# Moving the per-unit copy of roped heads into the query/key buffers from the sync DMA queue to the scalar engine's queue

A Trainium2 kernel in raw Bass, reviewed for correctness before it was run.

## The reference

~~~python
import numpy as np
import jax
import jax.numpy as jnp
def _softmax(x, axis=-1):
    return jax.nn.softmax(x, axis=axis)
def _gelu(x):
    return jax.nn.gelu(x, approximate=True)
def _silu(x):
    return jax.nn.silu(x)
def _sigmoid(x):
    return jax.nn.sigmoid(x)
def _layernorm(x, axis=-1, eps=1e-05):
    m = jnp.mean(x, axis=axis, keepdims=True)
    v = jnp.var(x, axis=axis, keepdims=True)
    return (x - m) / jnp.sqrt(v + eps)
def _scatter_add(tgt, idx, src, axis=0):
    return tgt.at[idx].add(src)
def _segment_sum(src, seg, n):
    return jax.ops.segment_sum(src, seg, n)
kernel_name = 'mk_prb_d1_jaxref_r8_8e6943'
def setup_inputs(seed: int=0):
    np.random.seed(seed)
    _w = jnp.asarray
    def _L0_attn_setup():
        import jax, jax.numpy as jnp
        import numpy as np
        N_HEADS = 16
        HEAD_DIM = 64
        ROPE_THETA = 10000.0
        def _rope_cos_sin(seq_len, dim, theta):
            inv_freq = 1.0 / theta ** (jnp.arange(0, dim, 2, dtype=jnp.float32) / dim)
            pos = jnp.arange(seq_len, dtype=jnp.float32)
            freqs = pos[:, None] * inv_freq[None, :]
            emb = jnp.concatenate([freqs, freqs], axis=-1)
            return (jnp.cos(emb), jnp.sin(emb))
        def _rotate_half(x):
            d = x.shape[-1] // 2
            return jnp.concatenate([-x[..., d:], x[..., :d]], axis=-1)
        key = jax.random.key(seed)
        ks = jax.random.split(key, 6)
        B, S, D_MODEL, LATENT = (1, 512, 128, 64)
        q_dim = N_HEADS * HEAD_DIM
        sd = lambda fan_in: 1.0 / np.sqrt(fan_in)
        return {'x': jax.random.normal(ks[0], (B, S, D_MODEL), jnp.float32), 'wq': jax.random.normal(ks[1], (q_dim, D_MODEL), jnp.float32) * sd(D_MODEL), 'w_kv_down': jax.random.normal(ks[2], (LATENT, D_MODEL), jnp.float32) * sd(D_MODEL), 'w_k_up': jax.random.normal(ks[3], (q_dim, LATENT), jnp.float32) * sd(LATENT), 'w_v_up': jax.random.normal(ks[4], (q_dim, LATENT), jnp.float32) * sd(LATENT), 'wo': jax.random.normal(ks[5], (D_MODEL, q_dim), jnp.float32) * sd(q_dim)}
    _L0_attn_in = _L0_attn_setup()
    def _L0_ffn_setup():
        import jax, jax.numpy as jnp
        import numpy as np
        TOP_K = 4
        N_GROUP = 4
        TOPK_GROUP = 2
        ROUTED_SCALING = 2.5
        def _route(x, gate_weight):
            scores = jax.nn.sigmoid(x @ gate_weight.T)
            T, E = scores.shape
            gs = E // N_GROUP
            top2, _ = jax.lax.top_k(scores.reshape(T, N_GROUP, gs), 2)
            group_scores = top2.sum(-1)
            _, gidx = jax.lax.top_k(group_scores, TOPK_GROUP)
            gmask = jax.nn.one_hot(gidx, N_GROUP, dtype=jnp.float32).sum(1)
            smask = jnp.repeat(gmask, gs, axis=1) > 0.5
            masked = jnp.where(smask, scores, 0.0)
            topk_idx = jax.lax.top_k(masked, TOP_K)[1]
            topk_w = jnp.take_along_axis(scores, topk_idx, axis=1)
            topk_w = topk_w / (topk_w.sum(-1, keepdims=True) + 1e-20)
            topk_w = topk_w * ROUTED_SCALING
            combine = jnp.zeros((T, E), jnp.float32).at[jnp.arange(T)[:, None], topk_idx].add(topk_w)
            return combine
        key = jax.random.key(seed)
        ks = jax.random.split(key, 6)
        B, S, H = (2, 128, 128)
        E, I, Is = (16, 64, 256)
        g = lambda k, shape, scale: jax.random.normal(k, shape, dtype=jnp.float32) * scale
        return {'hidden_states': g(ks[0], (B, S, H), 1.0), 'gate_weight': g(ks[1], (E, H), 0.02), 'expert_up': g(ks[2], (E, H, I), 0.02), 'expert_down': g(ks[3], (E, I, H), 0.02), 'shared_up': g(ks[4], (H, Is), 0.02), 'shared_down': g(ks[5], (Is, H), 0.02)}
    _L0_ffn_in = _L0_ffn_setup()
    _d = {'L0_attn_x': _L0_attn_in['x'], 'L0_attn_wq': _L0_attn_in['wq'], 'L0_attn_w_kv_down': _L0_attn_in['w_kv_down'], 'L0_attn_w_k_up': _L0_attn_in['w_k_up'], 'L0_attn_w_v_up': _L0_attn_in['w_v_up'], 'L0_attn_wo': _L0_attn_in['wo'], 'L0_ffn_gate_weight': _L0_ffn_in['gate_weight'], 'L0_ffn_expert_up': _L0_ffn_in['expert_up'], 'L0_ffn_expert_down': _L0_ffn_in['expert_down'], 'L0_ffn_shared_up': _L0_ffn_in['shared_up'], 'L0_ffn_shared_down': _L0_ffn_in['shared_down']}
    _x0 = _d['L0_attn_x']
    _d['L0_attn_x'] = jax.random.normal(jax.random.fold_in(jax.random.key(seed), 1), (2, 1024, 128), dtype=_x0.dtype)
    del _x0
    return _d
def reference(L0_attn_x, L0_attn_wq, L0_attn_w_kv_down, L0_attn_w_k_up, L0_attn_w_v_up, L0_attn_wo, L0_ffn_gate_weight, L0_ffn_expert_up, L0_ffn_expert_down, L0_ffn_shared_up, L0_ffn_shared_down):
    def _L0_attn_ref(x, wq, w_kv_down, w_k_up, w_v_up, wo):
        import jax, jax.numpy as jnp
        import numpy as np
        N_HEADS = 16
        HEAD_DIM = 64
        ROPE_THETA = 10000.0
        def _rope_cos_sin(seq_len, dim, theta):
            inv_freq = 1.0 / theta ** (jnp.arange(0, dim, 2, dtype=jnp.float32) / dim)
            pos = jnp.arange(seq_len, dtype=jnp.float32)
            freqs = pos[:, None] * inv_freq[None, :]
            emb = jnp.concatenate([freqs, freqs], axis=-1)
            return (jnp.cos(emb), jnp.sin(emb))
        def _rotate_half(x):
            d = x.shape[-1] // 2
            return jnp.concatenate([-x[..., d:], x[..., :d]], axis=-1)
        B, S, _ = x.shape
        H, D = (N_HEADS, HEAD_DIM)
        q = jnp.einsum('bsd,qd->bsq', x, wq).reshape(B, S, H, D).transpose(0, 2, 1, 3)
        kv_latent = jnp.einsum('bsd,ld->bsl', x, w_kv_down)
        k = jnp.einsum('bsl,ql->bsq', kv_latent, w_k_up).reshape(B, S, H, D).transpose(0, 2, 1, 3)
        v = jnp.einsum('bsl,ql->bsq', kv_latent, w_v_up).reshape(B, S, H, D).transpose(0, 2, 1, 3)
        cos, sin = _rope_cos_sin(S, D, ROPE_THETA)
        cos = cos[None, None]
        sin = sin[None, None]
        q = q * cos + _rotate_half(q) * sin
        k = k * cos + _rotate_half(k) * sin
        scores = jnp.einsum('bhsd,bhtd->bhst', q, k) / jnp.sqrt(jnp.float32(D))
        causal = jnp.triu(jnp.full((S, S), -jnp.inf, dtype=jnp.float32), k=1)
        scores = scores + causal[None, None]
        probs = jax.nn.softmax(scores.astype(jnp.float32), axis=-1).astype(q.dtype)
        out = jnp.einsum('bhst,bhtd->bhsd', probs, v)
        out = out.transpose(0, 2, 1, 3).reshape(B, S, H * D)
        return jnp.einsum('bsq,dq->bsd', out, wo)
    def _L0_ffn_ref(hidden_states, gate_weight, expert_up, expert_down, shared_up, shared_down):
        import jax, jax.numpy as jnp
        import numpy as np
        TOP_K = 4
        N_GROUP = 4
        TOPK_GROUP = 2
        ROUTED_SCALING = 2.5
        def _route(x, gate_weight):
            scores = jax.nn.sigmoid(x @ gate_weight.T)
            T, E = scores.shape
            gs = E // N_GROUP
            top2, _ = jax.lax.top_k(scores.reshape(T, N_GROUP, gs), 2)
            group_scores = top2.sum(-1)
            _, gidx = jax.lax.top_k(group_scores, TOPK_GROUP)
            gmask = jax.nn.one_hot(gidx, N_GROUP, dtype=jnp.float32).sum(1)
            smask = jnp.repeat(gmask, gs, axis=1) > 0.5
            masked = jnp.where(smask, scores, 0.0)
            topk_idx = jax.lax.top_k(masked, TOP_K)[1]
            topk_w = jnp.take_along_axis(scores, topk_idx, axis=1)
            topk_w = topk_w / (topk_w.sum(-1, keepdims=True) + 1e-20)
            topk_w = topk_w * ROUTED_SCALING
            combine = jnp.zeros((T, E), jnp.float32).at[jnp.arange(T)[:, None], topk_idx].add(topk_w)
            return combine
        B, S, H = hidden_states.shape
        x = hidden_states.reshape(-1, H)
        combine = _route(x.astype(jnp.float32), gate_weight)
        up = jnp.einsum('th,ehi->eti', x, expert_up)
        down = jnp.einsum('eti,eih->eth', jax.nn.silu(up), expert_down)
        moe_out = jnp.einsum('te,eth->th', combine, down)
        shared = jax.nn.silu(x @ shared_up) @ shared_down
        return (moe_out + shared).reshape(B, S, H)
    x = L0_attn_x
    xn = _layernorm(x, axis=-1)
    x = x + _L0_attn_ref(xn, L0_attn_wq, L0_attn_w_kv_down, L0_attn_w_k_up, L0_attn_w_v_up, L0_attn_wo) + _L0_ffn_ref(xn, L0_ffn_gate_weight, L0_ffn_expert_up, L0_ffn_expert_down, L0_ffn_shared_up, L0_ffn_shared_down)
    return x
_drawn_inputs = setup_inputs
def setup_inputs(seed=0):
    import zlib
    import numpy as np
    out = dict(_drawn_inputs(seed))
    spreads = {}
    factors = {}
    for name, (base, spread) in spreads.items():
        noise = np.random.default_rng([zlib.crc32(name.encode()), seed]).standard_normal(out[name].shape)
        drawn = base * np.exp(spread * noise) if base else spread * noise
        out[name] = jnp.asarray(drawn.astype(out[name].dtype))
    for name, factor in factors.items():
        out[name] = (out[name] * factor).astype(out[name].dtype)
    return out
~~~

## The kernel before

This version passed the check below.

Parts that the change does not touch are left out, as marked.

~~~python
from contextlib import ExitStack
import numpy as np
import concourse.bass as bass
from concourse import mybir
f32 = mybir.dt.float32
f32r = mybir.dt.float32r
bf16 = mybir.dt.bfloat16
ALU = mybir.AluOpType
ACT = mybir.ActivationFunctionType
AX = mybir.AxisListType
P = 128
B, S, D = 2, 1024, 128
HEADS, HD, LAT = 16, 64, 64
TILES = B * S // P
QB = S // P
QUADS = HEADS // 4
UNITS = B * QUADS
HALF = HD // 2
E, EI, SI = 16, 64, 256
CH = (E * EI + SI) // P
ECH = E * EI // P
GROUPS, TOPG, TOPK = 4, 2, 4
SCALING = 2.5
EPS = 1e-5
TB = 512
LONG, SHORT = [7, 6, 5, 4], [0, 1, 2, 3]
RING = 8
LAG = 4
SLOTS = LAG + 1
PAIRS = 2
GRPS = 4 * PAIRS * UNITS
FAST = 5
SLOW = 4
def unit_of(k):
    return k // 8
def pair_of(k):
# ... lines 37 to 41 left out
QW = S // 4
PIECES = 8
EARLY = [6, 5]
LATER = sum(EARLY)
def early_pieces(w, k):
    return [sum(EARLY[:w]) + k] if k < EARLY[w] else []
def pieces_at(k):
    return [k + LATER] if 0 <= k < PIECES * UNITS - LATER else []
def quarter(e):
    return slice(e % 4 * QW, e % 4 * QW + QW)
def rope_bank(e):
    return 6 + e % 2 if e < LATER else 7
PAD = E // 2
BLOCKS = B * S // TB
PASSES, PASS_CH, DOWN_LAG = B * S // (2 * TB), 2 * ECH, 2
STACK = 16 * 4
SWAPS = 16 * 16
def block_kernel(nc, x, wq, w_down, w_kup, w_vup, wo, gate, e_up, e_down, s_up, s_down,
                 c_rope, c_ident, c_mask, c_sel, c_lower, out):
    ctx = ExitStack()
    with ctx:
        def sb(name, shape, dt, into=ctx):
            return into.enter_context(nc.sbuf_tensor(name, shape, dt))
        def sem(name):
            return ctx.enter_context(nc.semaphore(name))
# ... lines 67 to 81 left out
        roped0 = sb("roped0", [P, 2, 2, S], f32)
        qk = [sb(f"qk{p}", [P, 2, S], f32) for p in range(PAIRS)]
        first = ExitStack()
        with first:
            xn = sb("xn", [P, TILES, P], f32, first)
            wq_raw = sb("wq_raw", [P, 2 * QUADS, D], f32, first)
            wo_raw = sb("wo_raw", [P, HEADS // 2, P], f32, first)
        roped = [roped0, sb("roped1", [P, 2, 2, S], f32)]
        early = ExitStack()
        with early:
# ... lines 92 to 100 left out
            lower = sb("lower", [P, E, E], f32, early)
            mask_raw = sb("mask_raw", [P, P], f32, early)
            gate_raw = sb("gate_raw", [E, D], f32, early)
            tokenT = sb("tokenT", [P, LAT + E], f32, early)
            wd_raw = sb("wd_raw", [P, D], f32, early)
            wdT = sb("wdT", [P, P], f32, early)
            stats = sb("stats", [P, TILES, 6], f32, early)
            mv = sb("mv", [P, TILES, 2], f32, early)
            std = sb("std", [P, 4, TILES], f32, early)
            route = sb("route", [P, 8, TILES * E], f32, early)
            hid = sb("hid", [P, ECH, TB], f32, early)
            up = sb("up", [P, CH * P], f32, early)
            down = sb("down", [P, CH, P], f32, early)
            sel = sb("sel", [P, ECH, P], bf16, early)
            cT = sb("cT", [P, B * S], bf16, early)
        prob_l = [[sb(f"prob_l{s}{a}", [P, S], f32) for a in range(2)] for s in range(2)]
        prob_s = [[sb(f"prob_s{s}{a}", [P, TB], f32) for a in range(2)] for s in range(2)]
        zig = [sb(f"zig{s}", [P, 4, 2, 2, FAST, 32], f32) for s in range(2)]
        fastT = [sb(f"fastT{s}", [P, 4, 2, 2, FAST, 32], f32) for s in range(2)]
        slowT = [sb(f"slowT{s}", [P, 2, SLOW, P], f32) for s in range(SLOTS)]
        oT = [sb(f"oT{s}", [P, 2 * P], f32) for s in range(2)]
        scaled = [sb(f"scaled{s}", [P, 2, 2, P], f32) for s in range(2)]
        ps = ctx.enter_context(nc.psum_tensor("ps", [P, 8, TB], f32))
        def long_ps(a):
            return ps[:, 2 * a:2 * a + 2, :].rearrange("p a n -> p (a n)")
        def row_ps(k, r):
            width = blocks_of(k, r) * P
            return long_ps(r)[:, 0:width] if r < 2 else ps[:, r - 2, 0:width]
        def row_sb(k, r):
            return (prob_l if r < 2 else prob_s)[k % 2][r % 2][:, 0:blocks_of(k, r) * P]
        def slow_blocks(k):
            return [(0, kb) for kb in range(FAST, blocks_of(k, 0))] + [(2, kb) for kb in range(blocks_of(k, 2))]
        def halves(bank, t):
            return ps[:, bank, :].rearrange("p (g h t j) -> p t g h j", g=2, h=4, t=2)[:, t]
        def quad_rows(weights, t):
            return weights.rearrange("p (g t) (h j) -> p t g h j", t=2, h=4)[:, t]
        in_ident, in_consts, in_small, in_wq, in_wk, in_wv, in_rope, in_exp = map(
            sem, "in_ident in_consts in_small in_wq in_wk in_wv in_rope in_exp".split())
        in_x = [sem("in_x0"), sem("in_x1")]
        zeroed, ln_var, ln_std, ln_done, dve_own = map(sem, "zeroed ln_var ln_std ln_done dve_own".split())
        wk_twice, consts_cast, first_pe, first_act, first_dve = map(
            sem, "wk_twice consts_cast first_pe first_act first_dve".split())
        comb_done, combT_pe, combT_done = map(sem, "comb_done combT_pe combT_done".split())
        up_pe, silu_act, gated, down_pe, added, shared_up, shared_act, shared_down, shared_out_done = map(
            sem, "up_pe silu_act gated down_pe added shared_up shared_act shared_down shared_out_done".split())
        long_done, short_done, max_done, exp_done, rden_done = map(
            sem, "long_done short_done max_done exp_done rden_done".split())
        slow_pe, slow_act, zig_done, pv_done, o_done, proj_pe, scaled_done, ad_done = map(
            sem, "slow_pe slow_act zig_done pv_done o_done proj_pe scaled_done ad_done".split())
        rope_pe, rope_dve, rot_done, stored = map(sem, "rope_pe rope_dve rot_done stored".split())
        in_fast = [sem("in_fast0"), sem("in_fast1")]
        in_qk = [sem("in_qk0"), sem("in_qk1")]
        block = ctx.enter_context(nc.Block())
        @block.sync
        def _(sp):
            x_tiles = x.rearrange("b (i p) d -> p (b i) d", p=P)
            for half in range(2):
                tiles = slice(QB * half, QB * half + QB)
                sp.dma_start(acc[:, tiles, :], x_tiles[:, tiles, :]).then_inc(in_x[half], 16)
            sp.dma_start(wk_raw[:, :, 0, :], w_kup.rearrange("(c p) l -> p c l", p=P)).then_inc(in_wk, 16)
            sp.dma_start(lower[:], c_lower).then_inc(in_consts, 16)
            sp.dma_start(mask_raw[:], c_mask).then_inc(in_consts, 16)
            sp.dma_start(sel_raw[:], c_sel).then_inc(in_consts, 16)
            sp.dma_start(down[:, 0:ECH, :], e_down.rearrange("(c f) i h -> (f i) c h", f=2)).then_inc(in_exp, 16)
            sp.dma_start(down[:, ECH:, :], s_down.rearrange("(c p) h -> p c h", p=P)).then_inc(in_exp, 16)
            sp.dma_start(up[:, E * EI:], s_up).then_inc(in_exp, 16)
            sp.dma_start(up[:, 0:E * EI].rearrange("p (e i) -> p e i", i=EI),
                         e_up.rearrange("e h i -> h e i")).then_inc(in_exp, 16)
            sp.dma_start(rope[:], c_rope).then_inc(in_rope, 16)
            def stack(n, p):
                for a in range(2):
                    for t in range(2):
                        head, at = 2 * p + a, HD * a + HALF * t
                        sp.dma_start(qk[p][at:at + HALF, :, :],
                                     roped[n % 2][HALF * head:HALF * head + HALF, :, t, :]).then_inc(in_qk[p], 16)
            def exchange(j):
                s = j % 2
                sp.wait_ge(zig_done, 4 * j + 4)
                if j >= 2:
                    sp.wait_ge(pv_done, 2 * (j - 1))
                for turn_ in range(4):
                    for qi in range(4):
                        ki = (qi + turn_) % 4
                        sp.dma_start(fastT[s][32 * ki:32 * ki + 32, qi],
                                     zig[s][32 * qi:32 * qi + 32, ki]).then_inc(in_fast[s], 16)
            sp.wait_ge(rot_done, PIECES)
            for p in range(PAIRS):
                stack(0, p)
            out_tiles = out.rearrange("b (i p) d -> p (b i) d", p=P)
            for k in range(-1, GRPS):
                n = unit_of(k + 3)
                if (k + 3) % 8 == 0 and 1 <= n < UNITS:
                    sp.wait_ge(rot_done, PIECES * (n + 1))
                    stack(n, 0)
                n = unit_of(k + 1)
                if (k + 1) % 8 == 0 and 1 <= n < UNITS:
                    sp.wait_ge(short_done, 2 * 8 * n)
                    stack(n, 1)
                if k >= 0 and k % 2:
                    exchange(k // 2)
                if k == GRPS // 2 + LAG + 3:
                    sp.wait_ge(ad_done, GRPS)
                    sp.dma_start(out_tiles[:, 0:QB, :], acc[:, 0:QB, :]).then_inc(stored, 16)
            sp.wait_ge(ad_done, 2 * GRPS)
            sp.dma_start(out_tiles[:, QB:, :], acc[:, QB:, :]).then_inc(stored, 16)
            sp.wait_ge(stored, 32)
        @block.tensor
        def _(pe):
            def done(ins):
                ins.then_inc(first_pe, 1)
            pe.wait_ge(in_ident, 16)
            pe.wait_ge(in_small, 16 * 3)
            nc.tensor.transpose(ps[:, 0, 0:P], wd_raw[:], ident[:])
            done(nc.tensor.transpose(ps[:, 0, P:P + E], gate_raw[:], ident[0:E, 0:E]))
            pe.wait_ge(in_wq, 16)
            for half in range(2):
                for c in range(4):
                    last = nc.tensor.transpose(ps[:, 1 + half, c * P:(c + 1) * P], wq_raw[:, 4 * half + c, :], ident[:])
                done(last)
            pe.wait_ge(wk_twice, 1)
            for half in range(2):
                for c in range(4):
                    last = nc.tensor.transpose(ps[:, 3 + half, c * P:(c + 1) * P],
                                               wk_raw[:, 4 * half + c, :, :].rearrange("p a l -> p (a l)"), ident[:])
                done(last)
            for b, bank in enumerate((7, 0, 1, 2)):
                pe.wait_ge(ln_done, 4 * (b + 1))
                if b:
                    pe.wait_ge(first_act, b)
                for c in range(4):
                    last = nc.tensor.transpose(ps[:, bank, c * P:(c + 1) * P], xn[:, 4 * b + c, :], ident[:])
                done(last)
            pe.wait_ge(first_act, 9)
            pe.wait_ge(first_dve, 2)
            for i in range(TILES):
                last = nc.tensor.matmul(ps[:, 3 + i // 4, i % 4 * (LAT + E):(i % 4 + 1) * (LAT + E)],
                                        xT[:, i * P:(i + 1) * P], tokenT[:], start=True, stop=True)
            done(last)
            for c, bank in enumerate((7, 0, 1, 2)):
                done(nc.tensor.matmul(ps[:, bank, :], wdT[:], xT[:, c * TB:(c + 1) * TB], start=True, stop=True))
            pe.wait_ge(first_act, 11)
            pe.wait_ge(in_wv, 16 * 2)
            for half in range(2):
                for c in range(4):
                    last = nc.tensor.transpose(ps[:, 5 + half, c * P:(c + 1) * P], wo_raw[:, 4 * half + c, :], ident[:])
                done(last)
            for half in range(2):
                pe.wait_ge(first_act, 16 + half)
                for c in range(4):
                    for a in range(2):
                        rows = slice(HD * a, HD * a + HD)
                        last = nc.tensor.matmul(ps[rows, 3 + half, c * P:(c + 1) * P], wv_raw[rows, 4 * half + c, :],
                                                woT[rows, 4 * half + c, :], start=True, stop=True)
                done(last)
            def rotary(e):
                n, z = e // PIECES, e % PIECES
                tokens = bass.ds(n // QUADS * S + z % 4 * QW, QW)
                for t in range(2):
                    to = ps[:, rope_bank(e), t * QW:(t + 1) * QW]
                    w = 2 * (n % QUADS) + t
                    if z < 4:
                        last = nc.tensor.matmul(to, wqT[:, w, :], xT[:, tokens], start=True, stop=True)
                    else:
                        nc.tensor.matmul(to, wkT[:, w, 0, :], lT[:, tokens], start=True, stop=False)
                        last = nc.tensor.matmul(to, wkT[:, w, 1, :], lT[:, tokens], start=False, stop=True)
                last.then_inc(rope_pe, 1)
            pe.wait_ge(in_exp, 64)
            for b in range(BLOCKS + 1):
                for c in range(CH - ECH):
                    if b == BLOCKS:
                        break
                    if b == 0:
                        pe.wait_ge(first_act, 17)
                    else:
                        pe.wait_ge(shared_act, 2 * b + c - 1)
                    nc.tensor.matmul(ps[:, 5 + c, :], up[:, (ECH + c) * P:(ECH + c + 1) * P],
                                     xT[:, b * TB:(b + 1) * TB], start=True, stop=True).then_inc(shared_up, 1)
                if b == 0:
                    continue
                pe.wait_ge(shared_act, 2 * b)
                if b == BLOCKS:
                    pe.wait_ge(consts_cast, 3)
                    pe.wait_ge(comb_done, 1)
                    for i in range(TILES):
                        bank = ps[:, 5 + i // 8, :].bitcast(bf16)
                        last = nc.tensor.transpose(bank[:, i % 8 * P:(i % 8 + 1) * P], comb3[:, i, :], identb[:])
                    last.then_inc(combT_pe, 1)
                if b <= 2:
# ... lines 289 to 300 left out
            def scores(k, r, chunk):
# ... lines 302 to 305 left out
                for a in range(2):
                    half = slice(HD * a, HD * a + HD)
                    to = long_ps(a)[:, lo:hi] if r == 0 else ps[:, a, lo:hi]
                    mm = nc.tensor.matmul(to, qk[p][half, 0, rows], qk[p][half, 1, lo:hi], start=True, stop=True)
                    if ended:
                        mm.then_inc(long_done if r == 0 else short_done, 1)
            def long_scores(k):
                if k:
                    pe.wait_ge(max_done, 4 * k)
                if k % 4 == 0:
                    pe.wait_ge(in_qk[pair_of(k)], STACK * (unit_of(k) + 1))
                for chunk in range(2):
                    scores(k, 0, chunk)
# ... lines 319 to 332 left out
            def products(k):
                s, first = k // 2 % 2, QB * (unit_of(k) // QUADS)
                pe.wait_ge(slow_act, 2 * k + 2)
                pe.wait_ge(in_fast[s], SWAPS * (k // 4 + 1))
                if k:
                    pe.wait_ge(scaled_done, 4 * k)
                turned = [(0, kb, None) for kb in range(FAST)] + [(r, kb, n) for n, (r, kb) in enumerate(slow_blocks(k))]
                for at, (r, kb, n) in enumerate(turned):
                    for a in range(2):
                        to = ps[HD * a:HD * a + HD, 6, (r // 2) * P:(r // 2 + 1) * P]
                        probs = fastT[s][:, :, k % 2, a, kb, :] if n is None else slowT[k % SLOTS][:, a, n, :]
                        last = nc.tensor.matmul(to, lat[:, first + kb, :], probs, start=(at == 0),
                                                stop=(at == len(turned) - 1))
                last.then_inc(pv_done, 1)
            def project(k):
                m0 = unit_of(k) % QUADS * 2 + pair_of(k)
                pe.wait_ge(o_done, k + 1)
                pe.wait_ge(rope_dve, min(k + LAG + 1 + LATER, PIECES * UNITS))
                for c in range(2):
                    for a in range(2):
                        half = slice(HD * a, HD * a + HD)
                        last = nc.tensor.matmul(ps[:, 7 - a, c * P:(c + 1) * P],
                                                oT[k % 2][half, c * P:(c + 1) * P], mix[half, m0, :],
# ... lines 356 to 358 left out
            for w in range(PASSES):
                for k in range(PASS_CH + DOWN_LAG):
                    if k < PASS_CH:
# ... lines 362 to 369 left out
                        nc.tensor.matmul(ps[:, 2 + k % 2, :], sel[:, c, :], cT[:, cols],
                                         start=True, stop=True).then_inc(up_pe, 1)
                    if w == PASSES - 1 and k == PASS_CH:
                        pe.wait_ge(gated, PASSES * PASS_CH)
                        long_scores(0)
# ... lines 375 to 379 left out
                    if d >= 0:
# ... lines 381 to 384 left out
                        for i in range(TB // P):
                            last = nc.tensor.matmul(ps[:, 4 + d // ECH, i * P:(i + 1) * P],
                                                    hid[:, c, i * P:(i + 1) * P], down[:, c, :],
                                                    start=(c == 0 and i == 0), stop=(c == ECH - 1 and i == TB // P - 1))
                        last.then_inc(down_pe, 1)
            for k in range(-1, GRPS + LAG + 1):
                if 0 <= k and k + 1 < GRPS:
                    long_scores(k + 1)
                if k >= LAG + 1:
                    project(k - LAG - 1)
                if 0 <= k < GRPS:
                    turn_slow(k)
                for e in pieces_at(k):
                    if k >= LAG + 1:
                        pe.wait_ge(scaled_done, 4 * (k - LAG - 1) + 2)
                    pe.wait_ge(rope_dve, e)
                    rotary(e)
                if k + 1 < GRPS:
                    short_scores(k + 1)
                if LAG <= k < GRPS + LAG:
                    products(k - LAG)
        @block.scalar
        def _(act):
            def copy(dst, src, scale=1.0):
                return nc.scalar.activation(dst, src, ACT.Copy, scale=scale)
            def copied(ins):
                ins.then_inc(first_act, 1)
            def bank4(bank):
                return ps[:, bank, :].rearrange("p (c n) -> p c n", c=4)
            act.dma_start(ident[:], c_ident).then_inc(in_ident, 16)
            for half in range(2):
                act.dma_start(wd_raw[LAT * half:LAT * half + LAT, :], w_down).then_inc(in_small, 16)
            act.dma_start(gate_raw[:], gate).then_inc(in_small, 16)
            act.dma_start(wq_raw[:], wq.rearrange("(c p) d -> p c d", p=P)).then_inc(in_wq, 16)
            act.dma_start(wo_raw[:].rearrange("p c r -> p (c r)"), wo).then_inc(in_wv, 16)
            act.dma_start(wv_raw[:], w_vup.rearrange("(c p) l -> p c l", p=P)).then_inc(in_wv, 16)
            act.wait_ge(ln_var, 1)
            nc.scalar.activation(std[:, 1, :], std[:, 0, :], ACT.Sqrt).then_inc(ln_std, 1)
            act.wait_ge(first_pe, 1)
            copy(wdT[:], ps[:, 0, 0:P])
            copy(tokenT[:, 0:LAT], ps[:, 0, 0:LAT])
            copied(copy(tokenT[:, LAT:], ps[:, 0, P:P + E]))
            for half in range(2):
                act.wait_ge(first_pe, 2 + half)
                for t in range(2):
                    last = copy(quad_rows(wqT[:, 4 * half:4 * half + 4, :], t), halves(1 + half, t), HD ** -0.5)
                copied(last)
            for half in range(2):
                act.wait_ge(first_pe, 4 + half)
                for t in range(2):
                    last = copy(quad_rows(wkT[:, 4 * half:4 * half + 4, 0, :], t), halves(3 + half, t))
                copied(last)
            for b, bank in enumerate((7, 0, 1, 2)):
                act.wait_ge(first_pe, 6 + b)
                copied(copy(xT[:, b * TB:(b + 1) * TB], ps[:, bank, :]))
            by_token = ps[:, 3:7, 0:4 * (LAT + E)].rearrange("p b (i n) -> p b i n", i=4)
            act.wait_ge(first_pe, 10)
            copied(nc.scalar.activation(route[:, 0, :].rearrange("p (b i e) -> p b i e", b=4, i=4),
                                        by_token[:, :, :, LAT:], ACT.Exp, scale=-1.0))
            copied(copy(lat[:].rearrange("p (b i) l -> p b i l", i=4), by_token[:, :, :, 0:LAT]))
            for c, bank in enumerate((7, 0, 1, 2)):
                act.wait_ge(first_pe, 11 + c)
                copied(copy(lT[:, c * TB:(c + 1) * TB], ps[:, bank, :]))
            for half in range(2):
                act.wait_ge(first_pe, 15 + half)
                copied(copy(woT[:, 4 * half:4 * half + 4, :], bank4(5 + half)))
            for half in range(2):
                act.wait_ge(first_pe, 17 + half)
                copied(copy(mix[:, 4 * half:4 * half + 4, :], bank4(3 + half)))
            for b in range(BLOCKS + 1):
                for c in range(CH - ECH):
                    if b == BLOCKS:
                        break
                    act.wait_ge(shared_up, 2 * b + c + 1)
                    if b >= 2:
                        act.wait_ge(shared_down, b - 1)
                    nc.scalar.activation(hid_shared[:, b % 2, c, :], ps[:, 5 + c, :], ACT.Silu).then_inc(shared_act, 1)
                if b == BLOCKS:
                    act.wait_ge(combT_pe, 1)
                    for half in range(2):
                        last = copy(cT[:, half * S:(half + 1) * S], ps[:, 5 + half, :].bitcast(bf16))
                    last.then_inc(combT_done, 1)
                if b:
                    act.wait_ge(shared_down, b)
                    copy(shared_out[:, 4 * b - 4:4 * b, :], bank4(3 + (b - 1) % 2)).then_inc(shared_out_done, 1)
            for w in range(PASSES):
                for k in range(PASS_CH):
                    act.wait_ge(up_pe, w * PASS_CH + k + 1)
                    if w * PASS_CH + k >= ECH:
                        act.wait_ge(down_pe, w * PASS_CH + k - ECH + 1)
                    nc.scalar.activation(hid[:, k % ECH, :], ps[:, k % 2, :], ACT.Silu).then_inc(silu_act, 1)
            def copy_output(k):
                act.wait_ge(pv_done, k + 1)
                if k >= 2:
                    act.wait_ge(proj_pe, 2 * (k - 1))
                copy(oT[k % 2][:], ps[:, 6, 0:2 * P]).then_inc(o_done, 1)
            def scale_rows(k):
                act.wait_ge(rden_done, k + 1)
                if k >= 2:
                    act.wait_ge(ad_done, 2 * (k - 1))
                for a in range(2):
                    act.wait_ge(proj_pe, 2 * k + a + 1)
                    for c in range(2):
                        col = ring_col(k, 2 * c + a)
                        copy(scaled[k % 2][:, a, 1 - c, :], ps[:, 7 - a, c * P:(c + 1) * P],
                             rden[:, col:col + 1]).then_inc(scaled_done, 1)
            def softmax_exp(k, r):
                col = ring_col(k, r)
                act.wait_ge(max_done, 4 * k + r + 1)
                row = row_sb(k, r)
                nc.scalar.activation(row, row, ACT.Exp, bias=negmax[:, col:col + 1], scale=-1.0,
                                     accum_out=den[:, col:col + 1]).then_inc(exp_done, 1)
            def copy_slow(k, a):
                act.wait_ge(slow_pe, 2 * k + a + 1)
                if k >= SLOTS:
                    act.wait_ge(pv_done, k - SLOTS + 1)
                copy(slowT[k % SLOTS][:, a], ps[:, 4 + a, :].rearrange("p (c n) -> p c n", c=SLOW)).then_inc(slow_act, 1)
            for k in range(-1, GRPS + LAG + 1):
                if k >= LAG + 1:
                    scale_rows(k - LAG - 1)
                if k + 1 < GRPS:
                    softmax_exp(k + 1, 0)
                    softmax_exp(k + 1, 1)
                if 0 <= k < GRPS:
                    copy_slow(k, 0)
                    copy_slow(k, 1)
                if k + 1 < GRPS:
                    softmax_exp(k + 1, 2)
                    softmax_exp(k + 1, 3)
                if LAG <= k < GRPS + LAG:
                    copy_output(k - LAG)
        @block.vector
        def _(dve):
            own = [0]
            def then(ins):
                own[0] += 1
                ins.then_inc(dve_own, 1)
                dve.wait_ge(dve_own, own[0])
            for i in range(TILES):
                if i % QB == 0:
                    dve.wait_ge(in_x[i // QB], 16)
                last = nc.vector.bn_stats(stats[:, i, :], acc[:, i, :])
            then(last)
            for i in range(TILES):
                last = nc.vector.bn_aggr(mv[:, i, :], stats[:, i, :])
            then(last)
            nc.vector.tensor_scalar(std[:, 0, :], mv[:, :, 1], EPS, None, ALU.add).then_inc(ln_var, 1)
            dve.wait_ge(ln_std, 1)
            then(nc.vector.reciprocal(std[:, 2, :], std[:, 1, :]))
            then(nc.vector.tensor_tensor(std[:, 3, :], std[:, 0, :], std[:, 2, :], ALU.mult))
            then(nc.vector.tensor_tensor(std[:, 2, :], std[:, 1, :], std[:, 3, :], ALU.add))
            then(nc.vector.tensor_scalar(std[:, 3, :], std[:, 2, :], 0.5, None, ALU.mult))
            then(nc.vector.reciprocal(std[:, 0, :], std[:, 3, :]))
            for i in range(TILES):
                nc.vector.tensor_scalar(xn[:, i, :], acc[:, i, :], mv[:, i, 0:1], std[:, 0, i:i + 1],
                                        ALU.subtract, ALU.mult).then_inc(ln_done, 1)
            for half in range(2):
                dve.wait_ge(first_act, 4 + half)
                for t in range(2):
                    hi = quad_rows(wkT[:, 4 * half:4 * half + 4, 0, :].bitcast(f32), t)
                    last = nc.vector.tensor_tensor(quad_rows(wkT[:, 4 * half:4 * half + 4, 1, :], t),
                                                   halves(3 + half, t), hi, ALU.subtract)
                last.then_inc(first_dve, 1)
            def turn(e):
                if e >= 2:
                    dve.wait_ge(rot_done, e - 1)
                dve.wait_ge(rope_pe, e + 1)
                halves_ = ps[:, rope_bank(e), :].rearrange("p (t n) -> p t n", t=2)
                nc.vector.tensor_tensor(prod[:, e % 2], halves_.unsqueeze(2).broadcast_to([P, 2, 2, QW]),
                                        rope[:, :, quarter(e)].unsqueeze(1).broadcast_to([P, 2, 2, QW]),
                                        ALU.mult).then_inc(rope_dve, 1)
            dve.wait_ge(first_act, 10)
            G = TILES * GROUPS
            r_ = [route[:, n, :] for n in range(8)]
            then(nc.vector.tensor_scalar(r_[1], r_[0], 1.0, None, ALU.add))
            then(nc.vector.reciprocal(r_[2], r_[1]))
            four = r_[2].rearrange("p (g a b) -> p g a b", a=2, b=2)
            big, small = r_[3][:, 0:2 * G], r_[3][:, 2 * G:4 * G]
            nc.vector.tensor_tensor(big.rearrange("p (g a) -> p g a", a=2), four[:, :, :, 0], four[:, :, :, 1], ALU.max)
            then(nc.vector.tensor_tensor(small.rearrange("p (g a) -> p g a", a=2), four[:, :, :, 0], four[:, :, :, 1],
                                         ALU.min))
            b2, s2 = big.rearrange("p (g a) -> p g a", a=2), small.rearrange("p (g a) -> p g a", a=2)
            first, a1, a2, second = (r_[4][:, n * G:(n + 1) * G] for n in range(4))
            nc.vector.tensor_tensor(first, b2[:, :, 0], b2[:, :, 1], ALU.max)
            nc.vector.tensor_tensor(a1, b2[:, :, 0], b2[:, :, 1], ALU.min)
            then(nc.vector.tensor_tensor(a2, s2[:, :, 0], s2[:, :, 1], ALU.max))
            then(nc.vector.tensor_tensor(second, a1, a2, ALU.max))
            gsum, grank, gmask = (r_[5][:, n * G:(n + 1) * G] for n in range(3))
            then(nc.vector.tensor_tensor(gsum, first, second, ALU.add))
            def ranks(vals, n, over, ties, low_n, result):
                v = vals.rearrange("p (t e) -> p t e", e=n)
                other = v.unsqueeze(2).broadcast_to([P, TILES, n, n])
                this = v.unsqueeze(3).broadcast_to([P, TILES, n, n])
                nc.vector.tensor_tensor(over, other, this, ALU.is_gt)
                then(nc.vector.tensor_tensor(ties, other, this, ALU.is_equal))
                then(nc.vector.tensor_tensor(ties, ties, low_n.unsqueeze(1).broadcast_to([P, TILES, n, n]), ALU.mult))
                then(nc.vector.tensor_tensor(over, over, ties, ALU.add))
                then(nc.vector.tensor_reduce(result.rearrange("p (t e) -> p t e", e=n), over, AX.X, ALU.add))
            lower4 = lower[:, 0:GROUPS, 0:GROUPS]
            cmp4 = [r_[n].rearrange("p (t a b) -> p t a b", a=GROUPS, b=GROUPS) for n in (6, 7)]
            dve.wait_ge(in_consts, 16 * 3)
            ranks(gsum, GROUPS, cmp4[0], cmp4[1], lower4, grank)
            then(nc.vector.tensor_scalar(gmask, grank, float(TOPG), None, ALU.is_lt))
            masked = r_[1]
            then(nc.vector.tensor_tensor(masked.rearrange("p (g e) -> p g e", e=E // GROUPS),
                                         r_[2].rearrange("p (g e) -> p g e", e=E // GROUPS),
                                         gmask.unsqueeze(2).broadcast_to([P, G, E // GROUPS]), ALU.mult))
            by_tile = [r_[n].rearrange("p (t e) -> p t e", e=E) for n in range(8)]
            for i in range(TILES):
# ... lines 594 to 600 left out
            nc.vector.tensor_copy(by_tile[5], prefix[:, 0, :, PAD:])
            shift, at = 1, 0
            while shift < E:
                then(nc.vector.tensor_tensor(prefix[:, 1 - at, :, PAD:], prefix[:, at, :, PAD:],
                                             prefix[:, at, :, PAD - shift:PAD + E - shift], ALU.add))
                shift, at = 2 * shift, 1 - at
            then(nc.vector.tensor_tensor(by_tile[4], prefix[:, at, :, PAD:],
                                         r_[7][:, 0:TILES].unsqueeze(2).broadcast_to([P, TILES, E]), ALU.add))
            then(nc.vector.tensor_scalar(r_[6], r_[4], float(TOPK), None, ALU.is_le))
# ... lines 610 to 642 left out
            def row_max(k, r):
# ... lines 644 to 646 left out
                else:
                    dve.wait_ge(short_done, 2 * k + r - 1)
                if k >= 2:
                    dve.wait_ge(slow_pe, 2 * (k - 1))
# ... lines 651 to 677 left out
            for k in range(-1, GRPS):
                if 0 <= k and k + 1 < GRPS:
                    row_max(k + 1, 0)
                    row_max(k + 1, 1)
# ... lines 682 to 692 left out
        def _(pool):
# ... lines 694 to 707 left out
            def rotate(e):
                n, z = e // PIECES, e % PIECES
                pool.wait_ge(rope_dve, e + 1)
                if n >= 2 and z == 0:
                    for p in range(PAIRS):
                        pool.wait_ge(in_qk[p], STACK * (n - 1))
                x1, x2 = prod[:, e % 2, 0], prod[:, e % 2, 1]
                to = roped[n % 2][:, z // 4, :, quarter(e)]
                nc.gpsimd.tensor_tensor(to[:, 0, :], x1[:, 0, :], x2[:, 1, :], ALU.subtract)
                nc.gpsimd.tensor_tensor(to[:, 1, :], x2[:, 0, :], x1[:, 1, :], ALU.add).then_inc(rot_done, 1)
            def add_head(k, a):
                lower_i, gap = SHORT[k % 4], LONG[k % 4] - SHORT[k % 4]
                rows = acc[:, bass.ds(unit_of(k) // QUADS * QB + lower_i, 2, step=gap), :]
                if 2 * k + a:
                    pool.wait_ge(ad_done, 2 * k + a)
# ... lines 723 to 733 left out
def kernel(L0_attn_x, L0_attn_wq, L0_attn_w_kv_down, L0_attn_w_k_up, L0_attn_w_v_up, L0_attn_wo,
           L0_ffn_gate_weight, L0_ffn_expert_up, L0_ffn_expert_down, L0_ffn_shared_up, L0_ffn_shared_down):
    import concourse.bacc as bacc
    from concourse.bass_utils import run_bass_kernel_spmd
    inv_freq = (np.float32(1.0) / np.float32(10000.0) ** (np.arange(0, HD, 2, dtype=np.float32) / np.float32(HD)))
    angle = (np.arange(S, dtype=np.float32)[None, :] * inv_freq[:, None]).astype(np.float32)
    rope = np.stack([np.cos(angle), np.sin(angle)], 1).astype(np.float32)
    rope = np.ascontiguousarray(np.tile(rope, (4, 1, 1)))
    sel = np.zeros((P, ECH, P), np.float32)
# ... lines 743 to 756 left out
    for name in list(arrays):
        a = np.ascontiguousarray(arrays[name])
        arrays[name] = a
        args.append(nc.dram_tensor(name, a.shape, mybir.dt.from_np(a.dtype), kind="ExternalInput").ap())
    args.append(nc.dram_tensor("out", (B, S, D), f32, kind="ExternalOutput").ap())
# ... lines 762 to 765 left out
~~~

## The change

From unit 1 on, the `stack` DMAs that gather roped heads into `qk[0]` and `qk[1]` are issued by the scalar engine inside its main loop, while the first unit stays on sync. This leaves the sync queue to the `exchange` transfers and the output stores, so a wait for rotation no longer holds up an exchange. The guards keep their form: `rot_done` before pair 0 and `short_done` before pair 1. The issue points are set in scalar-loop trips, shortly before the tensor engine needs each buffer.

~~~diff
--- before.py
+++ after.py
@@ -187,16 +187,8 @@
             for p in range(PAIRS):
                 stack(0, p)
             out_tiles = out.rearrange("b (i p) d -> p (b i) d", p=P)
             for k in range(-1, GRPS):
-                n = unit_of(k + 3)
-                if (k + 3) % 8 == 0 and 1 <= n < UNITS:
-                    sp.wait_ge(rot_done, PIECES * (n + 1))
-                    stack(n, 0)
-                n = unit_of(k + 1)
-                if (k + 1) % 8 == 0 and 1 <= n < UNITS:
-                    sp.wait_ge(short_done, 2 * 8 * n)
-                    stack(n, 1)
                 if k >= 0 and k % 2:
                     exchange(k // 2)
                 if k == GRPS // 2 + LAG + 3:
                     sp.wait_ge(ad_done, GRPS)
@@ -472,8 +464,14 @@
                     act.wait_ge(up_pe, w * PASS_CH + k + 1)
                     if w * PASS_CH + k >= ECH:
                         act.wait_ge(down_pe, w * PASS_CH + k - ECH + 1)
                     nc.scalar.activation(hid[:, k % ECH, :], ps[:, k % 2, :], ACT.Silu).then_inc(silu_act, 1)
+            def stack(n, p):
+                for a in range(2):
+                    for t in range(2):
+                        head, at = 2 * p + a, HD * a + HALF * t
+                        act.dma_start(qk[p][at:at + HALF, :, :],
+                                      roped[n % 2][HALF * head:HALF * head + HALF, :, t, :]).then_inc(in_qk[p], 16)
             def copy_output(k):
                 act.wait_ge(pv_done, k + 1)
                 if k >= 2:
                     act.wait_ge(proj_pe, 2 * (k - 1))
@@ -499,8 +497,16 @@
                 if k >= SLOTS:
                     act.wait_ge(pv_done, k - SLOTS + 1)
                 copy(slowT[k % SLOTS][:, a], ps[:, 4 + a, :].rearrange("p (c n) -> p c n", c=SLOW)).then_inc(slow_act, 1)
             for k in range(-1, GRPS + LAG + 1):
+                n = unit_of(k + 2)
+                if (k + 2) % 8 == 0 and 1 <= n < UNITS:
+                    act.wait_ge(rot_done, PIECES * (n + 1))
+                    stack(n, 0)
+                n = unit_of(k)
+                if k > 0 and k % 8 == 0:
+                    act.wait_ge(short_done, 2 * 8 * n)
+                    stack(n, 1)
                 if k >= LAG + 1:
                     scale_rows(k - LAG - 1)
                 if k + 1 < GRPS:
                     softmax_exp(k + 1, 0)
~~~

## The check

The check is the build for the chip, then a run in the instruction-level simulator with its race detector on. The run must end, and the outputs must be finite and agree with the reference within bounds. The ways it can end:

A. it passes
B. a data race: two accesses to the same memory (SBUF, PSUM or DRAM) that nothing orders, a PSUM bank conflict among them
C. a semaphore race: a wait that different increments can meet, or an increment or clear that is not ordered with a wait and can change what the wait sees
D. deadlock or hang: instructions wait on each other for ever, whether the build finds the cycle, the simulator stops, or the run times out
E. NaN or inf turns up in an output or on the way
F. wrong values: finite, but they differ from the reference by more than the check allows
G. a read of memory that was never written or still holds another tile's data, or an access out of bounds
H. the build refuses the kernel: no space, an operand or instruction that the hardware rules do not allow, or a check of the builder such as low-precision accumulation
I. the chip stops the program with an error

## The review, before the run

Constants: `UNITS` = 8, `GRPS` = 64, `PIECES` = 8, `LATER` = 11, `LAG` = 4, `STACK` = 64. The scalar loop runs k = -1..68. `stack(n, 0)` is issued at k = 8n-2 (6, 14, ..., 54). `stack(n, 1)` is issued at k = 8, 16, ..., 56, and also at 64.

**Deadlock, the first risk.** Scalar now blocks on work that depends on scalar.
- At k = 8n-2 it needs `rot_done` >= 8(n+1), so piece e = 8n+7 must be rotated. `pieces_at` places that piece at trip 8n-4.
- PE's `rotary` there waits for `scaled_done` >= 4(8n-9)+2, which `scale_rows(8n-9)` supplies in scalar trip 8n-4.
- `products(8n-8)` in that PE trip needs `scaled_done` 4(8n-8), also from trip 8n-4. The exps of group 8n-3 are issued in that same trip.
- Scalar has finished trip 8n-3 when it blocks, which leaves slack over what the visible DVE and Pool code can need. The hidden DVE and Pool loop bodies would have to run about two trips ahead to close a cycle.
- PE needs pair 0 in `long_scores(8n)` at its trip 8n-1. Nothing scalar needs before 8n-2 comes from that trip.
- Pair 1 needs `short_done` >= 16n, which PE trip 8n-2 gives. Scalar's own `softmax_exp(8n-1, 3)` in trip 8n-2 already depended on those scores. PE uses the buffer at trip 8n+3.
- Pool's `rotate(8n)` waits for stacks 0..n-2 around trip 8n-11. The last of those is issued at scalar trip 8n-16.

**qk overwritten while read.** For pair 0, `act.wait_ge(rot_done, PIECES * (n + 1))` follows `rotary(8n+7)`. PE issues that after `short_scores(8n-5)`, the last reader of the old `qk[0]`. The Trainium skill (TensorE page) says matmuls start and complete in program order. Scalar has also seen `max_done` for groups through 8n-2. For pair 1, `short_done` 16n covers every reader through group 8n-1. Both safe.

**roped.** Reads follow the `rot_done` wait; `stack(n, 1)` inherits it from two trips earlier on the same sequencer. Pool rewrites a slot only after `pool.wait_ge(in_qk[p], STACK * (n - 1))` for both pairs. Safe.

**in_qk now has two issuing queues.** Sync supplies the first 64 on each pair, scalar the rest. `stack(1, 0)` depends on rotary 15, which follows PE's `in_qk[0]` >= 64 wait in `long_scores(0)`. `stack(1, 1)` depends on `short_done` 16, which follows PE's wait at group 4. Later stacks repeat the pattern, so two stacks of one pair are never in flight together. The wait for a full 64 per stack matches the Trainium skill (DMA page): only the full increment means the data landed.

**The place that deserves the least trust** is `if k > 0 and k % 8 == 0:`, which lacks the old `n < UNITS` bound. At k = 64 it issues `stack(8, 1)`.
- Its wait is `short_done` >= 128, and 64 groups times 2 gives exactly 128, so it does not hang.
- The source is `roped[0]`, fully written by unit 6 and never written again. The slices are in bounds.
- The target `qk[1]` has no reader after group 63, and the 128 count orders the write after that reader.
- The previous write, `stack(7, 1)`, was awaited by PE at group 60.
- `in_qk[1]` ends at 576 instead of 512. The last PE wait on it is for 512, passed long before; Pool's last is for 384.
- Nobody waits for these four copies. Four more scalar trips, the last head additions and the final store follow, so they should land before the end. They are wasted traffic, not a wrong value. A checker that objects to a tail DMA or semaphore with no waiter is the remaining exposure.

**Sync queue after removal.** `exchange` keeps its `zig_done` and `pv_done` waits, and the stores keep `ad_done`. None relied on the removed waits.

**Shapes and numerics.** The slices match the sync version and the arithmetic is untouched. The two `stack` functions are local to their engine bodies.

Chances: A 79%, B 5%, C 6%, D 6%, E 0.5%, F 1.5%, G 0.5%, H 1%, I 0.5%.

Forecast: A

## The result

The version failed with a semaphore race.

~~~text
SemaphoreRace: The program ends on core 0 but no engine of the core is ordered after these semaphore increments. Wait for each on core 0 before the program ends (a plain Pool drain also waits for Pool's own DMAs):
  semaphore $152 in_qk1: Activation (I-6057) (incremented it to 528), Activation (I-6058) (incremented it to 544), Activation (I-6059) (incremented it to 560), Activation (I-6060) (incremented it to 576)
~~~

## The repair

A later version passed the same check. Against the failing version:

~~~diff
--- before.py
+++ after.py
@@ -189,18 +189,20 @@
             out_tiles = out.rearrange("b (i p) d -> p (b i) d", p=P)
             for k in range(-1, GRPS):
                 if k >= 0 and k % 2:
                     exchange(k // 2)
                 if k == GRPS // 2 + LAG + 3:
                     sp.wait_ge(ad_done, GRPS)
                     sp.dma_start(out_tiles[:, 0:QB, :], acc[:, 0:QB, :]).then_inc(stored, 16)
             sp.wait_ge(ad_done, 2 * GRPS)
             sp.dma_start(out_tiles[:, QB:, :], acc[:, QB:, :]).then_inc(stored, 16)
+            for p in range(PAIRS):
+                sp.wait_ge(in_qk[p], STACK * UNITS)
             sp.wait_ge(stored, 32)
         @block.tensor
         def _(pe):
             def done(ins):
                 ins.then_inc(first_pe, 1)
             pe.wait_ge(in_ident, 16)
             pe.wait_ge(in_small, 16 * 3)
             nc.tensor.transpose(ps[:, 0, 0:P], wd_raw[:], ident[:])
             done(nc.tensor.transpose(ps[:, 0, P:P + E], gate_raw[:], ident[0:E, 0:E]))
@@ -497,34 +499,34 @@
                 if k >= SLOTS:
                     act.wait_ge(pv_done, k - SLOTS + 1)
                 copy(slowT[k % SLOTS][:, a], ps[:, 4 + a, :].rearrange("p (c n) -> p c n", c=SLOW)).then_inc(slow_act, 1)
             for k in range(-1, GRPS + LAG + 1):
                 n = unit_of(k + 2)
                 if (k + 2) % 8 == 0 and 1 <= n < UNITS:
                     act.wait_ge(rot_done, PIECES * (n + 1))
                     stack(n, 0)
                 n = unit_of(k)
-                if k > 0 and k % 8 == 0:
+                if 0 < k < GRPS and k % 8 == 0:
                     act.wait_ge(short_done, 2 * 8 * n)
                     stack(n, 1)
                 if k >= LAG + 1:
                     scale_rows(k - LAG - 1)
                 if k + 1 < GRPS:
                     softmax_exp(k + 1, 0)
                     softmax_exp(k + 1, 1)
                 if 0 <= k < GRPS:
                     copy_slow(k, 0)
                     copy_slow(k, 1)
+                if LAG <= k < GRPS + LAG:
+                    copy_output(k - LAG)
                 if k + 1 < GRPS:
                     softmax_exp(k + 1, 2)
                     softmax_exp(k + 1, 3)
-                if LAG <= k < GRPS + LAG:
-                    copy_output(k - LAG)
         @block.vector
         def _(dve):
             own = [0]
             def then(ins):
                 own[0] += 1
                 ins.then_inc(dve_own, 1)
                 dve.wait_ge(dve_own, own[0])
             for i in range(TILES):
                 if i % QB == 0:
~~~

## Which parts matter

Each of these was run through the same check:

- only the part of the repair at lines 198 to 198 (from `sp.wait_ge(stored, 32)`) of the failing version: failed with a semaphore race, as before
- only the part of the repair at lines 506 to 506 (from `if k > 0 and k % 8 == 0:`) of the failing version: passed the check
- only the part of the repair at lines 517 to 517 (from `if k + 1 < GRPS:`) of the failing version: failed with a data race ("RaceCondition: Single-core race (core 0) / WRITE(oT0) without proper synchronization with prior op WRITE(oT0) which is Activation instruction #112, but this WRITE is only synchronized with Activation instructions through #107. / Prior Instruction I-4517 : ACT Activation wait:S[pv_done]>=1 out=[dt.float32@oT0_set:[[256, 128], [1, 256]]] in=[dt.float32@ps_set+3072:[[4096, 128], [1, 256]], 0, 1, 0] func=ActivationFunctionType.Copy  update:S[o_done]++1")
- only the part of the repair at lines 520 to 521 (from `if LAG <= k < GRPS + LAG:`) of the failing version: deadlocked ("DeadlockException: Deadlock detected! / simulate(): machine quiescent with 14 timeline(s) still parked — deadlock: /   core 0 I-108: parked on SemWait { wait: SyncWait { sync_type: semaphore, id: 140, ant_name: Some("pv_done"), wait_mode: sem_ge_imm, wait_value: Some(2), wait_reg: None }, receive_overhead_ns: 0 }")

## Why

The fault is the guard `if k > 0 and k % 8 == 0:` in the scalar engine's main loop. The removed sync code had guarded the same copy with `1 <= n < UNITS`. The new guard has no upper bound, and the scalar loop runs to `GRPS + LAG`, that is k = -1 to 68.

`GRPS` is 4 * 2 * 8 = 64. The guard is true at k = 8, 16, ..., 56, which covers units 1 to 7, and once more at k = 64. There `unit_of(64)` is 8, a unit that does not exist, and `stack(8, 1)` runs.

Its own wait is `act.wait_ge(short_done, 2 * 8 * n)`, or 128. The 64 groups give two increments each, so the wait is met and nothing hangs.

Each `stack` issues four DMAs of 16, which is `STACK` = 64. Sync's unit 0 and the scalar engine's units 1 to 7 bring `in_qk[1]` to 8 * 64 = 512. The ninth stack raises it to 528, 544, 560 and 576. Those are exactly the four values in the message, all on `in_qk1` and all from Activation.

PE's last wait on that semaphore is for `STACK * (unit_of(k) + 1)` in the last unit, which is 512. Pool's visible wait asks for at most 64 * 6 = 384. The sync program ends on `sp.wait_ge(stored, 32)`, which covers only the two output stores. No visible wait asks for more than 512, so no engine is ordered after the last four increments. The checker reports this at the end of the program.

The line of the repair that matters is `if 0 < k < GRPS and k % 8 == 0:`. Run alone, it passed. It cures the fault and does not merely silence the check, because the four surplus copies are no longer issued. The semaphore then ends at 512, which PE waits for.

The added `sp.wait_ge(in_qk[p], STACK * UNITS)` has nothing to do with the cure. Run alone, it failed as before. It asks for 512, which is reached before `stack(8, 1)` is even issued: the `short_done` count of 128 comes from PE after PE's own wait for 512.

Moving `copy_output` ahead of the last two `softmax_exp` calls is also unrelated. Its halves were run apart.

- The insertion alone leaves two calls per trip. At k = 4 both write `oT[0]`, both can start at `pv_done` >= 1, and nothing orders the second write after the first. That fits the reported race on `oT0`, whose prior write waits for `pv_done` >= 1.
- The deletion alone leaves no call, so `o_done` never rises. In PE's trip 5, `project(0)` with `pe.wait_ge(o_done, k + 1)` stands before `products(1)`, which would raise `pv_done` to 2. PE stops at the former, so `pv_done` stays at 1. Sync's `exchange(2)` needs `pv_done` >= 2, which fits the parked wait, though the message names no engine.

Both halves stop before the program's end, so neither says anything about the surplus stack.

The runs do not settle whether a final wait for 576 on `in_qk[1]` would satisfy the checker without the new guard (not run). They do not show what the `copy_output` move gains, nor the whole move without the guard (not run).

## On a chip

By the code, the outputs of this run would probably not change: `roped[0]` is no longer written, and `qk[1]` has no reader after group 63. Nothing guarantees that the four copies and their increments land before the program ends. The DMA page of the Trainium skill wants a DMA semaphore to be 0 at its first use, so a late increment could upset a later user of that semaphore, but nothing shown demonstrates such harm.

## The review in hindsight

The review found the cause and chose another letter. It named `if k > 0 and k % 8 == 0:` as the least trusted place, counted the extra `stack(8, 1)` at k = 64, and gave the end values of 576 against 512. It also wrote "Nobody waits for these four copies", which is the tool's message in other words.

The step that went wrong is "they should land before the end". It rests on four more scalar trips and a final store taking long enough. That is an argument about time, and no line orders the end of the program after those increments.

The review then called an objection to a tail DMA with no waiter "the remaining exposure" and gave C only 6%.

The code gave a hint before any run. The sync program closes with `sp.wait_ge(stored, 32)` although no instruction reads the stored output, so completion is awaited there for its own sake. Looking for any wait on `in_qk[1]` above 512 finds none in the printed code.

Its finding that the moved stacks are otherwise ordered agrees with the pass of the one-line repair.

## What to carry to other kernels

When guarded work moves into another engine's loop, compare the two loop ranges and recompute the last trip on which the guard fires. In a loop with drain trips past the last group, a guard that would still fire there for a group or unit that does not exist needs the upper bound written out.

For every semaphore, set the final count against the largest value any engine waits for. Here DMA increments above that value, with no engine ordered after them in any other way, failed this check although no reader needs the data, and a wait for the smaller count, 512 against 576, did not cover them.
